# A change to a kernel

A Trainium2 kernel in raw Bass. Each change is traced through the code before it is run; then its result is given, and at the end why.

## The inputs

The reference program's inputs, by name, type and shape:

~~~text
x: float32 [8, 64, 512]
ctx_1024: float32 [8, 1601, 512]
mask_SxS2_ik0: int32 [64, 1601]
L0_xattn_Wq: float32 [512, 512]
L0_xattn_Wk: float32 [512, 512]
L0_xattn_Wv: float32 [512, 512]
L0_xattn_gru_wih: float32 [1536, 512]
L0_xattn_gru_whh: float32 [1536, 512]
L0_xattn_gru_bih: float32 [1536]
L0_xattn_gru_bhh: float32 [1536]
L0_xattn_slot_norm_w: float32 [512]
L0_xattn_input_norm_w: float32 [512]
L0_attn_ln_w: float32 [512]
L0_attn_ln_b: float32 [512]
L0_attn_A_log: float32 [512, 16]
L0_attn_B_mat: float32 [512, 16]
L0_attn_C_mat: float32 [512, 16]
L0_attn_D_vec: float32 [512]
L0_attn_out_w: float32 [512, 512]
L0_attn_out_b: float32 [512]
L0_attn_ln2_w: float32 [512]
L0_attn_ln2_b: float32 [512]
L0_attn_ffn1_w: float32 [2048, 512]
L0_attn_ffn1_b: float32 [2048]
L0_attn_ffn2_w: float32 [512, 2048]
L0_attn_ffn2_b: float32 [512]
L0_ffn_conv_w: float32 [512, 512, 3]
L0_ffn_conv_b: float32 [512]
L0_ffn_wqkv: float32 [1536, 512]
L0_ffn_bqkv: float32 [1536]
L0_ffn_wo: float32 [512, 512]
L0_ffn_bo: float32 [512]
L0_ffn_ln1_g: float32 [512]
L0_ffn_ln1_b: float32 [512]
L0_ffn_gate_w: float32 [512, 8]
L0_ffn_gate_b: float32 [8]
L0_ffn_w1: float32 [8, 512, 2048]
L0_ffn_b1: float32 [8, 2048]
L0_ffn_w2: float32 [8, 2048, 512]
L0_ffn_b2: float32 [8, 512]
L0_ffn_ln2_g: float32 [512]
L0_ffn_ln2_b: float32 [512]
L1_xattn_Wq: float32 [512, 512]
L1_xattn_bq: float32 [512]
L1_xattn_Wk: float32 [512, 512]
L1_xattn_bk: float32 [512]
L1_xattn_Wv: float32 [512, 512]
L1_xattn_bv: float32 [512]
L1_xattn_Wo: float32 [512, 512]
L1_xattn_bo: float32 [512]
L1_attn_Wq: float32 [512, 512]
L1_attn_bq: float32 [512]
L1_attn_Wk: float32 [512, 512]
L1_attn_bk: float32 [512]
L1_attn_Wv: float32 [512, 512]
L1_attn_bv: float32 [512]
L1_attn_Wo: float32 [512, 512]
L1_attn_bo: float32 [512]
L1_ffn_router_w: float32 [512, 8]
L1_ffn_w1: float32 [8, 512, 2048]
L1_ffn_w2: float32 [8, 2048, 512]
~~~

## The kernel

This version passes the check below. Parts that the changes do not touch are left out, as marked.

~~~python
import numpy as np
import concourse.bass as bass
from concourse import mybir
from contextlib import ExitStack, contextmanager
FP32, BF16, I32 = mybir.dt.float32, mybir.dt.bfloat16, mybir.dt.int32
FP32R = mybir.dt.float32r
ALU, ACT, AX = mybir.AluOpType, mybir.ActivationFunctionType, mybir.AxisListType
B, S, D = 8, 64, 512
T = B * S
P = 128
KC = D // P
M = 1601
MT = -(-M // P)
# ... lines 14 to 16 left out
H, HD = 16, 32
G = H // KC
E_, F = 8, 2048
# ... lines 20 to 22 left out
RING = 4
MB = MP // 4
NEG = -1e30
# ... lines 26 to 38 left out
    VAT[_k] = _n
    _n += _w
NVEC = _n
ROWS = [("gate_b", 8), ("bv3", D), ("bv4", D), ("bv5", D), ("iota_slot", D), ("iota_e", 4 * E_), ("in_last", 1)]
RAT, _n = {}, 0
for _k, _w in ROWS:
# ... lines 45 to 51 stand in the diff
class Steps:
    def __init__(self, sems, own_key, marks, new):
        self.sems, self.own_key, self.marks, self.new = sems, own_key, marks, new
        self.count, self.i, self.inside = {}, None, None
    def load(self, key, name=None, by=16):
        self.count[key] = self.count.get(key, 0) + by
# ... lines 58 to 60 left out
    def step(self, name=None, by=1):
        return self.load(self.own_key, name, by)
    def same(self, name, other=None):
        self.new.at[name] = self.new.at[other] if other else (self.own_key, self.count[self.own_key], self.inside)
    def done(self, name, back=0):
        key, n, loop = self.marks.at.get(name, (self.own_key, 1, None))
        per, reps = self.marks.per.get((loop, key), (0, 1))
        if loop is None:
            return self.sems[key], n
        if loop == self.inside:
            assert n - per * back >= 0, (name, n, per)
            return self.sems[key], n - per * back + self.i * per
        return self.sems[key], n + per * (reps - 1)
    def last(self, *names, back=0):
        last = {}
        for name in names:
            key, n, _ = self.marks.at.get(name, (self.own_key, 1, None))
            if n >= last.get(key, (0, None))[0]:
                last[key] = n, name
        return [self.done(name, back) for _, name in last.values()]
    def ahead(self, name, key, loop):
        self.new.at[name] = (key, self.count[key], loop)
    def own(self):
        n = self.count.get(self.own_key, 0)
        if self.inside is not None:
            n = n + self.i * self.marks.per.get((self.inside, self.own_key), (0, 1))[0]
        return self.sems[self.own_key], n
    @contextmanager
    def loop(self, eng, name, reps):
        before = dict(self.count)
# ... lines 91 to 104 left out
def build(nc, marks, new, t, stages=(1, 2, 3, 4, 5, 6)):
    ctx = ExitStack()
    with ctx:
        address = {}
        def sb(name, shape, dt=FP32):
            address[name] = nc.sbuf_base
            return ctx.enter_context(nc.sbuf_tensor(name, shape, dt))
        def part(name, of, k=0, n=D):
            return nc.alloc_sbuf_tensor_at(name, [P, KC, n], FP32R, offset=address[of] + round(4 * k * KC * D))
        X = sb("X", [P, KC, T])
        TS = [sb(f"T{k}", [P, KC, T]) for k in range(6)]
        ring = [sb(f"ring{s}", [P, KC, D]) for s in range(RING)]
        RA, RB, RC = (sb(n, [P, MT * D]) for n in ("RA", "RB", "RC"))
        n0 = HALF[0][1]
        CT = [RA[:, 0:KC * n0 * P].rearrange("p (c m) -> p c m", c=KC),
              RA[:, KC * n0 * P:KC * MP].rearrange("p (c m) -> p c m", c=KC)]
        CN = [RB[:, 0:n0 * D].rearrange("p (m d) -> p m d", d=D),
              RB[:, n0 * D:MT * D].rearrange("p (m d) -> p m d", d=D)]
        RA4 = [RA[:, k * 2048:(k + 1) * 2048].rearrange("p (c m) -> p c m", c=KC) for k in range(3)]
# ... lines 124 to 129 stand in the diff
        gw = sb("gw", [P, 2, KC, E_])
        kconv = sb("kconv", [P, KC, S])
        RN = sb("RN", [P, B, MT])
        bsum = sb("bsum", [P, 12])
        inws = sb("inws", [P, 4])
        rstd = sb("rstd", [P, T])
        misc = sb("misc", [P, 512])
# ... lines 137 to 151 left out
        SLH, SLL = part("state_high", "RA", 2), part("state_low", "T1")
        SNH, SNL = part("update_high", "T5"), part("update_low", "PTs")
# ... lines 154 to 158 left out
        PS = ctx.enter_context(nc.psum_tensor("PS", [P, 8, 512], FP32))
# ... lines 160 to 166 left out
        def bank(k, n=512):
            return PS[:, k, 0:n]
# ... lines 169 to 185 left out
        slot, before, place = {}, {}, 0
        last = [None] * RING
# ... lines 188 to 216 left out
        bank_reader = {}
        def linear_pe(pe, at, tag, terms, banks, outs, after=(), chunks=None):
            for due in at.last(*after):
                pe.wait_ge(*due)
            for n, oc in enumerate(outs):
                k = banks[n % len(banks)]
                if bank_reader.get(k):
                    pe.wait_ge(*at.done(bank_reader[k]))
                for a, (w, x) in enumerate(terms):
                    if n == 0:
                        pe.wait_ge(*at.done(w))
                    for c in range(KC):
                        if chunks and n == 0 and a == 0:
                            pe.wait_ge(*at.done(f"{chunks}.{c}"))
                        mm = pe.matmul(bank(k), wt(w)[:, c, oc * P:(oc + 1) * P], x[:, c, :],
                                          start=(a == 0 and c == 0), stop=(a == len(terms) - 1 and c == KC - 1))
                mm.then_inc(*at.step(f"{tag}.{oc}"))
                bank_reader[k] = f"{tag}.{oc}.out"
            for w, _ in terms:
                at.same(w + ".used")
# ... lines 237 to 270 left out
        def norm_mean(pe, at, tag, x, after, k0=0):
# ... lines 272 to 281 left out
        def norm_scale(pe, at, tag, k0=0):
# ... lines 283 to 298 left out
        def norm_dve(dve, at, tag, x, y, w=None, b=None, xc=None, k0=0):
# ... lines 300 to 325 left out
        A_ = PTs[:, :, :]
# ... lines 327 to 334 left out
        GRU = [("whh0", "r", 0, True, False), ("whh2", "gh", 4, True, True), ("wih0", "r", 0, False, True),
# ... lines 336 to 350 left out
        def s1_pool(pool, at):
# ... lines 352 to 376 left out
            for it in range(3):
                L, N = f"s1.{it}", f"s1.{it + 1}"
# ... lines 379 to 407 left out
        def s1_pe(pe, at):
# ... lines 409 to 444 left out
            for it in range(3):
                L = f"s1.{it}"
                def scores(b, h):
                    m0, mt = HALF[h]
                    w = mt * S
                    if h == 0:
                        pe.wait_ge(*at.done(f"{L}.qb.{b}"))
                    for u in (0, 1):
                        pe.wait_ge(*at.done(f"{L}.ct{h}.{u}.{b}"))
                    for j in (0, 1):
                        pe.wait_ge(*at.done(bank_reader[2 * h + j]))
                        for c in range(KC):
                            for u in (0, 1):
                                mm = pe.matmul(PS[u * S:(u + 1) * S, 2 * h + j, 0:w], QP[:, c, u * S:(u + 1) * S],
                                               CT1[u][h][:, c, j * w:(j + 1) * w], start=(c == 0), stop=(c == KC - 1))
                        bank_reader[2 * h + j] = f"{L}.S{h}.{b}.out"
                    mm.then_inc(*at.step(f"{L}.S{h}.{b}"))
# ... lines 462 to 514 left out
                def recurrent(k):
                    w, tag, banks, first, last = GRU[k]
                    xh, xl, ready = (SLH, SLL, "state") if w[:3] == "whh" else (SNH, SNL, "update")
# ... lines 518 to 561 left out
        def s1_act(act, at):
# ... lines 563 to 565 left out
            def merged_out(j, kcs):
                g = GATES[j]
                for kc in kcs:
# ... lines 569 to 571 left out
                    act.activation(SPARE[j][kc], bank(MBANK[j][kc]).rearrange("p (c k) -> p c k", c=KC), ACT.Copy,
                                   scale=v("in_w", kc)).then_inc(*at.step(f"s1.m{g}.{kc}.out"))
# ... lines 574 to 579 left out
            def squares(b, h):
# ... lines 581 to 598 left out
            for it in range(3):
# ... lines 600 to 622 left out
                def exps(b, h):
                    m0, mt = HALF[h]
                    x = A_[:, m0:m0 + mt, :]
                    act.wait_ge(*at.done(f"{L}.sub{h}.{b}"))
                    act.activation(x, x, ACT.Exp).then_inc(*at.step(f"{L}.exp{h}.{b}"))
# ... lines 628 to 712 left out
            dve.tensor_tensor(kconv[:, :, 0:1], kconv[:, :, 0:1], vec[:, VAT["D"]:VAT["D"] + 4].unsqueeze(2), ALU.add).then_inc(*at.step("s2.response"))
            dve.wait_ge(*at.own())
        def s1_dve(dve, at):
# ... lines 716 to 720 left out
            def squares(b, h):
                m0, mt = HALF[h]
                dve.wait_ge(*at.done(f"s1.0.cn{h}.1.{b}"))
                for m in range(m0, m0 + mt):
                    dve.wait_ge(*at.own())
                    dve.scalar_tensor_tensor(out=unused[2], in0=cn(1, m), scalar=1.0, in1=cn(1, m), op0=ALU.mult, op1=ALU.mult,
                                             accum_out=ssq[:, 1, m:m + 1]).then_inc(*at.step())
# ... lines 728 to 741 left out
            for it in range(3):
# ... lines 743 to 764 left out
                def weights(b, h):
                    m0, mt = HALF[h]
                    x, sm = A_[:, m0:m0 + mt, :], stat[2 + h]
# ... lines 768 to 783 left out
                def normalise(b):
                    dve.wait_ge(*at.done(f"{L}.den.{b}"))
                    dve.tensor_scalar(rden, PS[:, DBANK[b], 448:449], 1e-6, None, ALU.add).then_inc(*at.step(f"{L}.rd.{b}"))
                    dve.wait_ge(*at.own())
                    dve.reciprocal(rden, rden).then_inc(*at.step())
                    dve.wait_ge(*at.own())
                    if b:
                        dve.wait_ge(*at.done(f"{L}.UT.{b - 1}"))
                    dve.tensor_scalar(UN, bank(6), rden, None, ALU.mult).then_inc(*at.step(f"{L}.un.{b}"))
# ... lines 793 to 945 left out
        def split_dve(dve, at, tag, x):
            for c in range(KC):
                dve.wait_ge(*at.done(f"{tag}.high{c}"))
                dve.tensor_tensor(XL[:, c, :], x[:, c, :], XH[:, c, :].bitcast(FP32), ALU.subtract).then_inc(*at.step(f"{tag}.split"))
# ... lines 950 to 954 left out
        def s2_pool(pool, at):
            pool.wait_ge(*at.done("s2.decay"))
            pool.tensor_tensor(pw[:, 0], abc[:, 1], abc[:, 2], ALU.mult).then_inc(*at.step())
            for j in range(1, S):
                pool.wait_ge(*at.own())
                pool.tensor_tensor(pw[:, j], pw[:, j - 1], abc[:, 0], ALU.mult).then_inc(*at.step("s2.powers"))
            first_low_pool(pool, at, FFN)
        def s2_pe(pe, at):
# ... lines 963 to 978 left out
            for due in at.last("s2.split", *(f"s2.out.{c}.out" for c in range(KC))):
                pe.wait_ge(*due)
# ... lines 981 to 983 left out
        def s2_act(act, at):
# ... lines 985 to 989 left out
            for c in CONV_PE:
                act.wait_ge(*at.done(f"s2.lags.{c}.{S // LAGS - 1}"))
                n = pe_from[c] * S
                act.activation(Y2[:, c, n:T], bank(c)[:, n:T], ACT.Silu).then_inc(*at.step())
# ... lines 994 to 1000 left out
        def s2_dve(dve, at):
# ... lines 1002 to 1006 left out
            for c, b0, b1 in dve_shares:
                dve.tensor_scalar(Y2[:, c, b0 * S:b1 * S], N2[:, c, b0 * S:b1 * S], kconv[:, c, 0:1], None, ALU.mult).then_inc(*at.step("s2.conv"))
            for j in range(1, S):
                for c, b0, b1 in dve_shares:
                    dve.wait_ge(sems["vector_done"], at.count["vector_done"] - len(dve_shares) + 1)
                    dve.scalar_tensor_tensor(out=y[:, c, b0:b1, j:S], in0=xn[:, c, b0:b1, 0:S - j], scalar=kconv[:, c, j:j + 1],
                                                 in1=y[:, c, b0:b1, j:S], op0=ALU.mult, op1=ALU.add).then_inc(*at.step("s2.conv"))
            for c in range(KC):
                dve.wait_ge(*at.done(f"s2.out.{c}"))
                dve.scalar_tensor_tensor(out=R2[:, c, :], in0=bank(c), scalar=v("out_b", c), in1=R2[:, c, :],
                                             op0=ALU.add, op1=ALU.add).then_inc(*at.step(f"s2.out.{c}.out"))
            at.same("s2.res", "s2.out.3.out")
# ... lines 1019 to 1021 left out
            for c in range(KC):
                dve.tensor_tensor(X[:, c, :], X[:, c, :], R2[:, c, :], ALU.add).then_inc(*at.step())
            expert_dve(dve, at, "s2.ffn", FFN, TS[3])
            for c in range(KC):
                dve.wait_ge(*at.done(f"s2.ffn.y{c}"))
                dve.wait_ge(*at.own())
# ... lines 1028 to 1102 stand in the diff
                for g in range(KC):
                    act.wait_ge(*at.done(f"{tag}.T{bp}.{g}"))
# ... lines 1105 to 1151 stand in the diff
                if tt == 0:
                    pe.wait_ge(*at.done(w))
                for c in range(KC):
# ... lines 1155 to 1163 stand in the diff
        X3, Q3, K3, V3, O3 = TS[1], TS[2], TS[3], TS[4], TS[0]
        def MOE(k):
            return f"s3.moe.{EXPERT[k]}"
        PB = RA[:, 0:E_ * T].rearrange("p (e t) -> p e t", e=E_)
        gl = misc[:, 64:96].rearrange("p (a e) -> p a e", e=E_)
        gm, gs = misc[:, 96:100], misc[:, 100:104]
        gT = misc[0:E_, 0:0 + 512]
        ga = RC[:, 0:32].rearrange("p (a e) -> p a e", e=E_)
        gst = RC[:, 64:128]
        def gate_pe(pe, at, tag, x, w, after):
            for due in at.last(*after):
                pe.wait_ge(*due)
# ... lines 1176 to 1183 left out
        def gate_act(act, at, tag):
            act.wait_ge(*at.done(f"{tag}.sub"))
            act.activation(ga, ga, ACT.Exp).then_inc(*at.step(f"{tag}.exp"))
        def gate_dve(dve, at, tag, bias):
            ps = PS[:, 0, 0:32].rearrange("p (a e) -> p a e", e=E_)
            bc = lambda a: a.unsqueeze(2).broadcast_to([P, 4, E_])
            dve.wait_ge(*at.done(f"{tag}.logits"))
            if bias:
                dve.tensor_tensor(ga, ps, row("gate_b", E_).unsqueeze(1).broadcast_to([P, 4, E_]), ALU.add).then_inc(*at.step(f"{tag}.logits.out"))
            else:
                dve.tensor_copy(ga, ps).then_inc(*at.step(f"{tag}.logits.out"))
            dve.wait_ge(*at.own())
            dve.tensor_reduce(gst[:, 0:4], ga, AX.X, ALU.max).then_inc(*at.step())
            dve.wait_ge(*at.own())
            dve.tensor_tensor(ga, ga, bc(gst[:, 0:4]), ALU.subtract).then_inc(*at.step(f"{tag}.sub"))
            dve.wait_ge(*at.done(f"{tag}.exp"))
            dve.tensor_reduce(gst[:, 4:8], ga, AX.X, ALU.add).then_inc(*at.step())
            dve.wait_ge(*at.own())
            dve.reciprocal(gst[:, 4:8], gst[:, 4:8]).then_inc(*at.step())
            dve.wait_ge(*at.own())
            dve.tensor_tensor(ga, ga, bc(gst[:, 4:8]), ALU.mult).then_inc(*at.step(f"{tag}.probs"))
        def s3_pool(pool, at):
            if 2 in stages:
# ... lines 1207 to 1213 stand in the diff
            norm_pe(pe, at, "s3.ln", X, chunk_steps("s2.ffn.y", ".out") if 2 in stages else ["x"])
            for due in at.last("s3.padded", "s3.pad"):
                pe.wait_ge(*due)
            for oc in range(KC):
                if bank_reader.get(oc):
                    pe.wait_ge(*at.done(bank_reader[oc]))
# ... lines 1220 to 1223 left out
                        mm = pe.matmul(bank(oc), wt(f"s3.conv{k}")[:, c, oc * P:(oc + 1) * P], XPAD[:, c, :, k:k + S],
                                          start=(k == 0 and c == 0), stop=(k == 2 and c == KC - 1))
                mm.then_inc(*at.step(f"s3.cv.{oc}"))
                bank_reader[oc] = f"s3.cv.{oc}.out"
            for k in range(3):
                at.same(f"s3.conv{k}.used", "s3.cv.3")
# ... lines 1230 to 1237 stand in the diff
            pe.wait_ge(*at.done("s3.g.probs"))
            for tt in range(4):
                mm = pe.transpose(PS[0:E_, 1, tt * P:(tt + 1) * P], ga[:, tt, :], C["ident"])
            mm.then_inc(*at.step("s3.gT"))
            pe.wait_ge(*at.done("s3.gT.out"))
            for x in range(E_):
# ... lines 1244 to 1246 left out
                mm = pe.matmul(bank(k), C["ident"][0:E_, x:x + 1].broadcast_to([E_, P]), gT, start=True, stop=True)
                mm.then_inc(*at.step(f"s3.pb.{x}"))
            for due in at.last("s3.pb.6.out", "s3.pb.7.out", "s3.split"):
                pe.wait_ge(*due)
# ... lines 1251 to 1255 left out
        def s3_act(act, at):
# ... lines 1257 to 1265 left out
            act.activation(gT, PS[0:E_, 1, :], ACT.Copy).then_inc(*at.step("s3.gT.out"))
# ... lines 1267 to 1269 left out
            with at.loop(act, "s3.loop", E_) as i:
                expert_act(act, at, "s3.moe", MOE, ACT.Relu, lambda k: vec[:, bass.ds(i * 16 + (VAT["b1"] + k), 1)], TS[0], True)
            norm_act(act, at, "s3.ln2", "eps5", X3)
        def s3_dve(dve, at):
            norm_dve(dve, at, "s3.ln", X, TS[0], xc=TS[0])
# ... lines 1275 to 1282 stand in the diff
                                             op0=ALU.add, op1=ALU.add).then_inc(*at.step(f"s3.o.{c}.out"))
            dve.wait_ge(*at.own())
            norm_dve(dve, at, "s3.ln1", X3, X3, w="ln1_g", b="ln1_b", xc=X3)
            gate_dve(dve, at, "s3.g", True)
            split_dve(dve, at, "s3", X3)
# ... lines 1288 to 1290 left out
            with at.loop(dve, "s3.loop", E_) as i:
                expert_dve(dve, at, "s3.moe", MOE, TS[0])
                for c in range(KC):
                    dve.wait_ge(*at.done(f"s3.moe.y{c}"))
                    dve.wait_ge(*at.own())
                    dve.scalar_tensor_tensor(out=tmp[:, c, :], in0=bank(4 + c), scalar=vec[:, bass.ds(i * 4 + (VAT["b2"] + c), 1)],
                                                 in1=PB[:, i, :], op0=ALU.add, op1=ALU.mult).then_inc(*at.step(f"s3.moe.y{c}.out"))
                    dve.wait_ge(*at.own())
                    dve.tensor_tensor(acc[:, c, :], acc[:, c, :], tmp[:, c, :], ALU.add).then_inc(*at.step())
            dve.wait_ge(*at.own())
            dve.wait_ge(*at.done("s3.moe.y3"))
            for c in range(KC):
                dve.tensor_tensor(X3[:, c, :], X3[:, c, :], acc[:, c, :], ALU.add).then_inc(*at.step(f"s3.x5.{c}"))
# ... lines 1304 to 1307 left out
            for c in range(KC):
                dve.tensor_tensor(X[:, c, :], X[:, c, :], acc[:, c, :], ALU.add).then_inc(*at.step(f"x3.{c}"))
# ... lines 1310 to 1326 left out
        SCALE = HD ** -0.5
# ... lines 1328 to 1332 left out
        def s4_pool(pool, at):
# ... lines 1334 to 1336 left out
            for b in range(B):
                N, L = f"s4.{b}", f"s4.{b - 1}"
# ... lines 1339 to 1347 left out
                pool.tensor_tensor(CL[0][:, :, :], CT[0][:, :, :], CH[0][:, :, :].bitcast(FP32), ALU.subtract).then_inc(*at.step(f"{N}.low0"))
# ... lines 1349 to 1352 left out
        def s4_pe(pe, at):
            norm_pe(pe, at, "s4.ln", X, chunk_steps("x3.") if 3 in stages else ["x"])
            linear_pe(pe, at, "s4.q", [("s4.wq", N4)], (0, 1, 2, 3), range(KC), chunks="s4.ln.done")
            for due in at.last("s4.wk.low", "s4.wv.low", *(f"s4.q.{c}.out" for c in range(KC))):
                pe.wait_ge(*due)
            (wkh, wkl), (wvh, wvl) = W4["wk"], W4["wv"]
            def keys(b, h):
                N = f"s4.{b}"
# ... lines 1361 to 1378 left out
            def vals(b, h, js):
                N = f"s4.{b}"
# ... lines 1381 to 1396 left out
            def scores(b, g, h):
                N = f"s4.{b}"
                if g == 0 and h == 0:
                    pe.wait_ge(*at.done(f"{N}.qs"))
                    pe.wait_ge(*at.done("s4.pad"))
                    pe.wait_ge(*at.done(f"{N}.K1.7.out"))
                for turn, heads in enumerate(((0, 1, 2, 3), (1, 0, 3, 2))):
                    for a in heads:
                        q, jj = a // 2, (a % 2) ^ turn
                        if not turn and a % 2 == 0 and (g or h):
                            pe.wait_ge(*at.done(f"{N}.m{g}.0.{q}" if h else f"{N}.m{g - 1}.1.{q}"))
                        r, j = slice(a * HD, (a + 1) * HD), 2 * h + jj
                        mm = pe.matmul(PS[(a % 2) * S:(a % 2 + 1) * S, 2 * q + jj, 0:MB], QS[r, g, :], KT[r, g, j * MB:(j + 1) * MB],
                                       start=True, stop=True)
                        if turn and a % 2 == 0:
                            mm.then_inc(*at.step(f"{N}.S{g}.{h}.{q}"))
            def transposes(b, g, k, q):
                N = f"s4.{b}"
# ... lines 1415 to 1426 left out
            def values(b, g, k):
                N = f"s4.{b}"
                m0, n = TG[k]
                s = (g * NG + k) * 2
                if k == 0 and (g or b):
                    pe.wait_ge(*at.done(f"{N}.o{g - 1}.out" if g else f"s4.{b - 1}.o{KC - 1}.out"))
                for due in at.last(f"{N}.t{s}.out", f"{N}.t{s + 1}.out"):
                    pe.wait_ge(*due)
                for j in range(n):
                    for q in (0, 1):
                        f = (2 * g + q) * S
                        mm = pe.matmul(PS[q * S:(q + 1) * S, 6, 0:P], VT[:, m0 + j, f:f + S], turned[(s + q) % 4][:, j, :],
                                       start=(m0 + j == 0), stop=(m0 + j == MT - 1))
                mm.then_inc(*at.step(f"{N}.v{g}.{k}"))
# ... lines 1441 to 1468 left out
            N = f"s4.{B - 1}"
# ... lines 1470 to 1479 left out
        def s4_act(act, at):
# ... lines 1481 to 1489 left out
            def keys_out(b, h):
                N = f"s4.{b}"
# ... lines 1492 to 1500 left out
            def exps(b, g, q):
                N = f"s4.{b}"
                x = prob[2 * (g % 2) + q]
                act.wait_ge(*at.done(f"{N}.m{g}.1.{q}"))
                act.activation(x, x, ACT.Exp, bias=least4[g % 2][q][:, 1:2], scale=-1.0,
                               accum_out=total4[g % 2][q]).then_inc(*at.step(f"{N}.exp{g}.{q}"))
            def turn_out(b, s):
                to, of = turn_wait(act, at, b, s)
# ... lines 1509 to 1520 left out
        def s4_dve(dve, at):
            dve.wait_ge(*at.done("mask"))
# ... lines 1523 to 1526 left out
            dve.tensor_scalar(maskneg[:, :], keep, -NEG, NEG, ALU.mult, ALU.add).then_inc(*at.step())
            dve.tensor_reduce(flag, keep, AX.X, ALU.max).then_inc(*at.step("s4.flag"))
            norm_dve(dve, at, "s4.ln", X, N4, xc=N4)
            for w in ("wk", "wv"):
                dve.wait_ge(*at.done(f"s4.{w}.high"))
                dve.tensor_tensor(W4[w][1][:, :, :], wt(f"s4.{w}")[:, :, :], W4[w][0][:, :, :].bitcast(FP32), ALU.subtract).then_inc(*at.step(f"s4.{w}.low"))
            for c in range(KC):
                dve.wait_ge(*at.done(f"s4.q.{c}.out"))
            def maxima(b, g, h, q):
                N, a = f"s4.{b}", g % 2
                dve.wait_ge(*at.done(f"{N}.S{g}.{h}.{q}"))
                if h:
                    dve.wait_ge(*at.done(f"{N}.m{g}.0.{q}"))
                cols = slice(2 * h * MB, 2 * (h + 1) * MB)
                dve.tensor_tensor_reduce(out=prob[2 * a + q][:, cols].rearrange("p (j m) -> p j m", m=MB),
                                         in0=PS[:, 2 * q:2 * q + 2, 0:MB], in1=maskneg[:, cols].rearrange("p (j m) -> p j m", m=MB),
                                         scale=-SCALE, scalar=least4[a][q][:, 0:1] if h else 3e38, op0=ALU.add, op1=ALU.min,
                                         accum_out=least4[a][q][:, h:h + 1]).then_inc(*at.step(f"{N}.m{g}.{h}.{q}"))
            def normalise(b, g, q):
                x, sm = prob[2 * (g % 2) + q], total4[g % 2][q]
                dve.wait_ge(*at.done(f"s4.{b}.exp{g}.{q}"))
                dve.reciprocal(sm, sm).then_inc(*at.step())
                dve.wait_ge(*at.own())
                dve.tensor_scalar(x, x, sm, flag, ALU.mult, ALU.mult).then_inc(*at.step(f"s4.{b}.p{g}.{q}"))
            def values_in(b, h, js):
                N = f"s4.{b}"
                m0, mt = HALF[h]
                for j in js:
                    dve.wait_ge(*at.done(f"{N}.V{h}.{j}"))
                    dve.tensor_tensor(VT[:, m0 + j, :], bank(4 + (m0 + j) % 2), row("bv4", D), ALU.add).then_inc(*at.step(f"{N}.V{h}.{j}.out"))
                    if h == 0 and j < KC:
                        dve.wait_ge(*at.done(f"{N}.high1.{j}"))
                        dve.tensor_tensor(CL[1][:, j, :], CT[1][:, j, :], CH[1][:, j, :].bitcast(FP32), ALU.subtract).then_inc(*at.step(f"{N}.low1"))
            def turn_out(b, s):
                to, of = turn_wait(dve, at, b, s)
                dve.tensor_copy(to, of).then_inc(*at.step(f"s4.{b}.t{s}.out"))
            def out(b, g):
                N = f"s4.{b}"
                dve.wait_ge(*at.done(f"{N}.v{g}.{NG - 1}"))
                for q in (0, 1):
                    for r in (0, 1):
                        k = q * S + r * HD
                        dve.tensor_copy(O4[k:k + HD, g, b * S:(b + 1) * S], PS[k:k + HD, 6, r * S:(r + 1) * S]).then_inc(*at.step(f"{N}.o{g}.out"))
            for b in range(B):
# ... lines 1571 to 1584 left out
                for g in range(KC):
# ... lines 1586 to 1590 left out
                    if g + 1 < KC:
                        normalise(b, g + 1, 0)
                    turn_out(b, g * 2 * NG + BY_DVE[1])
                    if g + 1 < KC:
                        normalise(b, g + 1, 1)
                    out(b, g)
            for c in range(KC):
                dve.wait_ge(*at.done(f"s4.wo_.{c}"))
                dve.scalar_tensor_tensor(out=X[:, c, :], in0=bank(c), scalar=v("bo4", c), in1=X[:, c, :],
                                             op0=ALU.add, op1=ALU.add).then_inc(*at.step(f"s4.wo_.{c}.out"))
# ... lines 1601 to 1613 stand in the diff
                dve.tensor_tensor(tmp[:, c, :], bank(banks[c]), trig[:, 1, :], ALU.mult).then_inc(*at.step(f"{tag}.{c}.out"))
                dve.tensor_tensor(x[:, c, :], x[:, c, :], trig[:, 0, :], ALU.mult).then_inc(*at.step())
                dve.wait_ge(*at.own())
                dve.tensor_tensor(x[:, c, :], x[:, c, :], tmp[:, c, :], ALU.add).then_inc(*at.step(f"{tag}.done"))
        def s5_pool(pool, at):
            if 4 in stages:
                pool.wait_ge(*at.done("s4.S3.1.1"))
# ... lines 1621 to 1635 stand in the diff
            linear_out(act, at, "s5.q", (0, 1, 2, 3), range(KC), lambda ps, c: act.activation(Q5[:, c, :], ps, ACT.Identity, bias=v("bq5", c)))
            linear_out(act, at, "s5.k", (4, 5, 6, 7), range(KC), lambda ps, c: act.activation(K5[:, c, :], ps, ACT.Identity, bias=v("bk5", c)))
            attn_act(act, at, "s5.at")
        def s5_dve(dve, at):
            norm_dve(dve, at, "s5.ln", X, N5, xc=N5)
            dve.wait_ge(*at.done("trig"))
# ... lines 1642 to 1648 stand in the diff
                                             op0=ALU.add, op1=ALU.add).then_inc(*at.step(f"s5.o.{c}.out"))
            at.same("x5", "s5.o.3.out")
        N6, XT, SEL, SELG, SELT, EIN = TS[0], TS[1], TS[2], TS[3], TS[4], TS[5]
        YS = TS[1]
        EB = QB
# ... lines 1654 to 1658 left out
        def s6_pe(pe, at):
            norm_pe(pe, at, "s6.ln", X, chunk_steps("s5.o.", ".out") if 5 in stages else ["x"])
            gate_pe(pe, at, "s6.g", N6, 1, ["s6.ln.done"])
            for tt in range(4):
# ... lines 1663 to 1667 left out
                mm.then_inc(*at.step(f"s6.xt{tt}"))
# ... lines 1669 to 1676 left out
            for due in at.last("s6.sel", "s6.pos.out", *(f"s6.xt{k}.out" for k in range(4))):
                pe.wait_ge(*due)
# ... lines 1679 to 1688 left out
            for due in at.last(*(f"s6.ein{k}.out" for k in range(4)), *(f"s6.selt{k}.out" for k in range(4))):
                pe.wait_ge(*due)
# ... lines 1691 to 1802 left out
        def _(sync):
# ... lines 1804 to 1806 left out
            for name, tile in order:
# ... lines 1808 to 1831 left out
                else:
# ... lines 1833 to 1836 left out
                    with at.loop(sync, "s6.loop", E_ // 2 - 1) as i:
                        for n in range(AHEAD6, 2 * AHEAD6):
                            sync.wait_ge(*at.done(f"s6.w{n - AHEAD6}.used"))
                            sync.dma_start(wt6(n), t["experts6"][i, n]).then_inc(*at.load(home6[n % AHEAD6][1], f"s6.w{n}"))
                        for n in range(AHEAD6):
                            sync.wait_ge(*at.done(f"s6.w{n + AHEAD6}.used"))
                            sync.dma_start(wt6(n), t["experts6"][i + 1, n]).then_inc(*at.load(home6[n][1]))
                    for n in range(AHEAD6, 2 * AHEAD6):
                        sync.wait_ge(*at.done(f"s6.w{n - AHEAD6}.used"))
                        sync.dma_start(wt6(n), t["experts6"][E_ // 2 - 1, n]).then_inc(*at.load(home6[n % AHEAD6][1]))
            sync.wait_ge(*at.done(f"x{max(stages)}"))
            sync.dma_start(t["out"], X[:, :, :]).then_inc(*at.load("out_stored", "stored"))
            sync.wait_ge(sems["out_stored"], 16)
        @block.gpsimd
        def _(pool):
            at = Steps(sems, "pool_done", marks, new)
# ... lines 1853 to 1855 left out
            pool.dma_start(PR[:, 0, :].bitcast(I32), t["mask"]).then_inc(*at.load("mask_loaded", "mask"))
# ... lines 1857 to 1860 left out
        def _(act):
            at = Steps(sems, "scalar_done", marks, new)
            act.wait_ge(*at.done("x"))
            act.activation(rstd[:, 2 * P:2 * P + 1], C["ident"][:, 0:1], ACT.Copy).then_inc(*at.step(by=AHEAD))
# ... lines 1865 to 1868 left out
        def _(pe):
# ... lines 1870 to 1872 left out
            pe.matmul(bank(7, 1), C["ident"], C["ident"][:, 0:1], start=True, stop=True).then_inc(*at.step(by=AHEAD))
# ... lines 1874 to 1877 left out
        def _(dve):
            at = Steps(sems, "vector_done", marks, new)
            dve.wait_ge(*at.done("x"))
            dve.tensor_copy(idb[:, :], C["ident"]).then_inc(*at.step("idb", AHEAD))
# ... lines 1882 to 1887 left out
def layout(i):
# ... lines 1889 to 1909 left out
    eps = {"eps5": np.full((P, 1), 1e-5, np.float32), "eps6": np.full((P, 1), 1e-6, np.float32)}
    vecs = np.concatenate([eps[n] if n in eps else f(src[n]).reshape(-1, P).T for n, _ in VECS], axis=1)
    rep = lambda a: np.broadcast_to(a, (P, a.shape[-1]))
    rows = np.concatenate([rep(f(f0 + "gate_b")), rep(f(f0 + "bqkv")[2 * D:]), rep(f("L1_xattn_bv")), rep(f("L1_attn_bv")),
                           rep(np.arange(D, dtype=np.float32)), rep(np.tile(np.arange(E_, dtype=np.float32), 4)),
                           (np.arange(P)[:, None] < MLAST).astype(np.float32)], axis=1)
# ... lines 1916 to 1927 stand in the diff
    mask[:, :M] = np.concatenate([f("mask_SxS2_ik0")] * 2)
    return {
        "x": feat(f("x")), "ctxN": ctx.reshape(B, MT, P, D).transpose(0, 2, 1, 3),
        "ctxT": ctx.reshape(B, MP, KC, P).transpose(0, 3, 2, 1), "mask": mask,
        "tiles": np.stack([_tiles(w)[0] for w in tiles]),
        "experts3": experts(f(f0 + "w1"), f(f0 + "w2")),
        "experts6": experts(f("L1_ffn_w1"), f("L1_ffn_w2")).reshape(E_ // 2, 2, 8, P, KC, D).transpose(0, 2, 1, 3, 4, 5).reshape(E_ // 2, 16, P, KC, D),
        "vecs": vecs, "rows": rows, "gates": gates, "abc": abc,
        "squares": squares.transpose(1, 0, 2), "trig": np.stack([np.cos(ang), np.sin(ang)], axis=1),
# ... lines 1937 to 1953 left out
~~~

## The check

Each version is built for the chip and then run in the instruction-level simulator with its race detector on. The run must end, and the outputs must be finite and agree with the reference within bounds. A version can fail by a data race, a semaphore race, a deadlock, NaN or inf, wrong values, a read of memory that it has not written, or a refusal by the build. The simulator fills memory that was never written with NaN and refuses most reads of bytes that still belong to an earlier tile.

## Change 1, to the kernel above

~~~diff
--- before.py
+++ after.py
@@ -45,7 +45,7 @@
     RAT[_k] = _n
     _n += _w
 NROW = _n
-SQ = ["ident", "ones_d", "ones", "blockmask", "causal", "earlier", "rot"]
+SQ = ["ident", "ones_d", "ones", "causal0", "causal1", "earlier", "rot"]
 class Marks:
     def __init__(self):
         self.at, self.per = {}, {}
@@ -124,6 +124,7 @@
         RB4 = [RB[:, k * 2048:(k + 1) * 2048].rearrange("p (c m) -> p c m", c=KC) for k in range(3)]
         RC4 = [RC[:, k * 2048:(k + 1) * 2048].rearrange("p (c m) -> p c m", c=KC) for k in range(3)]
         sq = sb("sq", [P, len(SQ), P])
+        causal = sq[:, SQ.index("causal0"):SQ.index("causal0") + 2, :].rearrange("p a (b k) -> p (a b) k", k=S)
         C = {n: sq[:, k, :] for k, n in enumerate(SQ)}
         vec = sb("vec", [P, NVEC])
         rows = sb("rows", [P, NROW])
@@ -1028,75 +1029,57 @@
                 dve.scalar_tensor_tensor(out=X[:, c, :], in0=bank(4 + c), scalar=v("ffn2_b", c), in1=X[:, c, :],
                                              op0=ALU.add, op1=ALU.add).then_inc(*at.step(f"s2.ffn.y{c}.out"))
             at.same("x2", "s2.ffn.y3.out")
-        KBD = [RB4[0], RB4[1]]
         PT = RC4[1]
         probs = [x.rearrange("p c (h k) -> p (c h) k", k=P) for x in (RC4[0], RA4[0])]
-        least = [misc[:, 0:H], misc[:, 16:16 + H]]
+        raw5 = [RB[:, k * 1024:(k + 1) * 1024].rearrange("p (h k) -> p h k", k=S) for k in (0, 1)]
+        peak = [misc[:, 0:H], misc[:, 16:16 + H]]
         sums = [misc[:, 32:32 + H], misc[:, 48:48 + H]]
         probsT = PT.rearrange("p c (h k) -> p (c h) k", k=P)
         NBP = T // P
-        HALF_H = H // 2
-        def attn_pool(pool, at, tag, K, ready):
-            for x in KBD:
-                pool.memset(x[:, :, :], 0.0).then_inc(*at.step(f"{tag}.zero"))
-            pool.wait_ge(*at.own())
-            for due in at.last(*ready):
-                pool.wait_ge(*due)
-            for bp in range(1, NBP):
-                if bp >= 2:
-                    pool.wait_ge(*at.done(f"{tag}.S{bp - 2}"))
-                for a in range(G):
-                    pool.tensor_copy(KBD[bp % 2][a * HD:(a + 1) * HD, :, a * P:(a + 1) * P],
-                                        K[a * HD:(a + 1) * HD, :, bp * P:(bp + 1) * P]).then_inc(*at.step(f"{tag}.kb{bp}"))
-        def attn_pe(pe, at, tag, Q, V, ready):
-            def scores(bp):
-                pe.wait_ge(*at.done(f"{tag}.kb{bp}"))
-                for g in range(KC):
-                    if bp:
-                        pe.wait_ge(*at.done(f"{tag}.masked{bp - 1}.{g // 2}"))
-                    elif bank_reader.get(g):
-                        pe.wait_ge(*at.done(bank_reader[g]))
-                    mm = pe.matmul(bank(g), Q[:, g, bp * P:(bp + 1) * P], KBD[bp % 2][:, g, :], start=True, stop=True)
-                    if g % 2:
-                        mm.then_inc(*at.step(f"{tag}.S{bp}.{g // 2}"))
-                at.same(f"{tag}.S{bp}")
-            def values(bp):
-                for g in range(KC):
-                    pe.wait_ge(*at.done(f"{tag}.p{bp}.{g // 2}"))
-                    k = 4 + g % 3
+        def attn_pool(pool, at, tag):
+            for k, x in enumerate(probs):
+                pool.memset(x, 0.0).then_inc(*at.step(f"{tag}.zero{k}"))
+        def scores_pe(pe, at, tag, Q, K, bp):
+            if bp:
+                pe.wait_ge(*at.done(f"{tag}.raw{bp - 1}"))
+            else:
+                for k in range(G):
                     if bank_reader.get(k):
                         pe.wait_ge(*at.done(bank_reader[k]))
-                    for a in range(G):
-                        mm = pe.transpose(PS[:, k, a * P:(a + 1) * P], probs[bp % 2][:, G * g + a, :], C["ident"])
-                    mm.then_inc(*at.step(f"{tag}.T{bp}.{g}"))
-                    bank_reader[k] = f"{tag}.T{bp}.{g}.out"
-                if bank_reader.get(7):
-                    pe.wait_ge(*at.done(bank_reader[7]))
-                for g in range(KC):
-                    pe.wait_ge(*at.done(f"{tag}.T{bp}.{g}.out"))
-                    for a in range(G):
-                        h = G * g + a
-                        mm = pe.matmul(PS[a * HD:(a + 1) * HD, 7, g * P:(g + 1) * P], V[:, bp, h * HD:(h + 1) * HD],
-                                          probsT[:, h, :], start=True, stop=True)
-                mm.then_inc(*at.step(f"{tag}.O{bp}"))
-                bank_reader[7] = f"{tag}.O{bp}.out"
-            for due in at.last(*ready):
-                pe.wait_ge(*due)
-            scores(0)
-            scores(1)
-            for bp in range(NBP):
-                values(bp)
-                if bp + 2 < NBP:
-                    scores(bp + 2)
             for g in range(KC):
-                bank_reader[g] = f"{tag}.masked{NBP - 1}.1"
+                for a in range(G):
+                    r = slice(a * HD, (a + 1) * HD)
+                    for u in (0, 1):
+                        m = slice((2 * bp + u) * S, (2 * bp + u + 1) * S)
+                        mm = pe.matmul(PS[u * S:(u + 1) * S, a, g * S:(g + 1) * S], Q[r, g, m], K[r, g, m], start=True, stop=True)
+            mm.then_inc(*at.step(f"{tag}.S{bp}"))
+            if bp == NBP - 1:
+                bank_reader.update({k: f"{tag}.raw{bp}" for k in range(G)})
+        def values_of(pe, at, tag, V, bp):
+            for g in range(KC):
+                if g == 0:
+                    pe.wait_ge(*at.done(f"{tag}.p{bp}"))
+                k = 4 + g % 3
+                if bank_reader.get(k):
+                    pe.wait_ge(*at.done(bank_reader[k]))
+                for a in range(G):
+                    mm = pe.transpose(PS[:, k, a * P:(a + 1) * P], probs[bp % 2][:, G * a + g, :], C["ident"])
+                mm.then_inc(*at.step(f"{tag}.T{bp}.{g}"))
+                bank_reader[k] = f"{tag}.T{bp}.{g}.out"
+            if bank_reader.get(7):
+                pe.wait_ge(*at.done(bank_reader[7]))
+            for g in range(KC):
+                pe.wait_ge(*at.done(f"{tag}.T{bp}.{g}.out"))
+                for a in range(G):
+                    h = G * g + a
+                    mm = pe.matmul(PS[a * HD:(a + 1) * HD, 7, g * P:(g + 1) * P], V[:, bp, h * HD:(h + 1) * HD],
+                                      probsT[:, h, :], start=True, stop=True)
+            mm.then_inc(*at.step(f"{tag}.O{bp}"))
+            bank_reader[7] = f"{tag}.O{bp}.out"
         def attn_act(act, at, tag):
             def exps(bp):
-                for h in range(H):
-                    if h % HALF_H == 0:
-                        act.wait_ge(*at.done(f"{tag}.least{bp}.{h // HALF_H}"))
-                    act.activation(probs[bp % 2][:, h, :], probs[bp % 2][:, h, :], ACT.Exp, bias=least[bp % 2][:, h:h + 1],
-                                   accum_out=sums[bp % 2][:, h:h + 1]).then_inc(*at.step(f"{tag}.exp{bp}.{h // HALF_H}"))
+                act.wait_ge(*at.done(f"{tag}.sub{bp}"))
+                act.activation(raw5[bp % 2], raw5[bp % 2], ACT.Exp, scale=HD ** -0.5).then_inc(*at.step(f"{tag}.exp{bp}"))
             exps(0)
             exps(1)
             for bp in range(NBP):
@@ -1105,47 +1088,58 @@
                     if bp:
                         act.wait_ge(*at.done(f"{tag}.O{bp - 1}"))
                     act.activation(PT[:, g, :], bank(4 + g % 3), ACT.Copy).then_inc(*at.step(f"{tag}.T{bp}.{g}.out"))
-                if bp and bp + 1 < NBP:
-                    exps(bp + 1)
-        def attn_dve(dve, at, tag, K, ready, O, mask):
-            dve.wait_ge(*at.done(f"{tag}.zero"))
-            for due in at.last(*ready):
-                dve.wait_ge(*due)
-            for a in range(G):
-                dve.tensor_copy(KBD[0][a * HD:(a + 1) * HD, :, a * P:(a + 1) * P],
-                                K[a * HD:(a + 1) * HD, :, 0:P]).then_inc(*at.step(f"{tag}.kb0"))
+                if bp + 2 < NBP:
+                    exps(bp + 2)
+        def attn_dve(dve, at, tag, O, mask, values):
             def maxima(bp):
+                x, m = raw5[bp % 2], peak[bp % 2]
+                ps = PS[:, 0:G, 0:KC * S].rearrange("p a (g k) -> p a g k", k=S)
+                dve.wait_ge(*at.done(f"{tag}.S{bp}"))
                 if bp >= 2:
-                    dve.wait_ge(*at.done(f"{tag}.T{bp - 2}.3"))
-                for q in (0, 1):
-                    dve.wait_ge(*at.done(f"{tag}.S{bp}.{q}"))
-                    x, m = probs[bp % 2][:, q * HALF_H:(q + 1) * HALF_H, :], least[bp % 2][:, q * HALF_H:(q + 1) * HALF_H]
-                    dve.scalar_tensor_tensor(out=x, in0=PS[:, 2 * q:2 * q + 2, :].rearrange("p g (a k) -> p (g a) k", k=P),
-                                                 scalar=HD ** -0.5, in1=mask.unsqueeze(1).broadcast_to([P, HALF_H, P]),
-                                                 op0=ALU.mult, op1=ALU.add).then_inc(*at.step(f"{tag}.masked{bp}.{q}"))
+                    dve.wait_ge(*at.done(f"{tag}.p{bp - 2}"))
+                if mask:
+                    dve.tensor_tensor(x.rearrange("p (a g) k -> p a (g k)", a=G), PS[:, 0:G, 0:KC * S],
+                                      causal.rearrange("p g k -> p (g k)").unsqueeze(1).broadcast_to([P, G, KC * S]), ALU.add).then_inc(*at.step(f"{tag}.raw{bp}"))
                     dve.wait_ge(*at.own())
                     dve.tensor_reduce(m, x, AX.X, ALU.max).then_inc(*at.step())
                     dve.wait_ge(*at.own())
-                    dve.tensor_scalar(m, m, -1.0, None, ALU.mult).then_inc(*at.step(f"{tag}.least{bp}.{q}"))
+                    dve.tensor_tensor(x, x, m.unsqueeze(2).broadcast_to([P, H, S]), ALU.subtract).then_inc(*at.step(f"{tag}.sub{bp}"))
+                    return
+                dve.tensor_reduce(m.rearrange("p (a g) -> p a g", a=G), ps, AX.X, ALU.max).then_inc(*at.step())
+                dve.wait_ge(*at.own())
+                dve.tensor_tensor(x.rearrange("p (a g) k -> p a g k", a=G), ps,
+                                  m.rearrange("p (a g) -> p a g", a=G).unsqueeze(3).broadcast_to([P, G, KC, S]), ALU.subtract).then_inc(*at.step(f"{tag}.sub{bp}"))
+                at.same(f"{tag}.raw{bp}", f"{tag}.sub{bp}")
+            def normalise(bp):
+                x, sm = raw5[bp % 2], sums[bp % 2]
+                dve.wait_ge(*at.done(f"{tag}.exp{bp}"))
+                dve.tensor_reduce(sm, x, AX.X, ALU.add).then_inc(*at.step())
+                dve.wait_ge(*at.own())
+                dve.reciprocal(sm, sm).then_inc(*at.step())
+                dve.wait_ge(*at.own())
+                if bp >= 2:
+                    dve.wait_ge(*at.done(f"{tag}.T{bp - 2}.3"))
+                else:
+                    dve.wait_ge(*at.done(f"{tag}.zero{bp}"))
+                for u in (0, 1):
+                    r = slice(u * S, (u + 1) * S)
+                    dve.tensor_tensor(probs[bp % 2][r, :, r], x[r, :, :], sm[r, :].unsqueeze(2).broadcast_to([S, H, S]), ALU.mult).then_inc(*at.step(f"{tag}.p{bp}"))
             def out(bp):
                 dve.wait_ge(*at.done(f"{tag}.O{bp}"))
                 dve.tensor_copy(O[:, :, bp * P:(bp + 1) * P], PS[:, 7, :].rearrange("p (g k) -> p g k", k=P)).then_inc(*at.step(f"{tag}.O{bp}.out"))
             maxima(0)
+            values(0, 2)
             maxima(1)
+            values(2, 4)
             for bp in range(NBP):
-                for q in (0, 1):
-                    x, sm = probs[bp % 2][:, q * HALF_H:(q + 1) * HALF_H, :], sums[bp % 2][:, q * HALF_H:(q + 1) * HALF_H]
-                    dve.wait_ge(*at.done(f"{tag}.exp{bp}.{q}"))
-                    dve.reciprocal(sm, sm).then_inc(*at.step())
-                    dve.wait_ge(*at.own())
-                    dve.tensor_tensor(x, x, sm.unsqueeze(2).broadcast_to([P, HALF_H, P]), ALU.mult).then_inc(*at.step(f"{tag}.p{bp}.{q}"))
+                normalise(bp)
+                if bp + 2 < NBP:
+                    maxima(bp + 2)
                 if bp:
                     out(bp - 1)
-                    if bp + 1 < NBP:
-                        maxima(bp + 1)
             out(NBP - 1)
-        def values_pe(pe, at, tag, w, x, banks):
-            for tt in range(T // P):
+        def values_pe(pe, at, tag, w, x, banks, tts=range(T // P)):
+            for tt in tts:
                 k = banks[tt % len(banks)]
                 if bank_reader.get(k):
                     pe.wait_ge(*at.done(bank_reader[k]))
@@ -1155,9 +1149,10 @@
                     mm = pe.matmul(bank(k), x[:, c, tt * P:(tt + 1) * P], wt(w)[:, c, :], start=(c == 0), stop=(c == KC - 1))
                 mm.then_inc(*at.step(f"{tag}.{tt}"))
                 bank_reader[k] = f"{tag}.{tt}.out"
-            at.same(w + ".used", f"{tag}.3")
-        def values_dve(dve, at, tag, V, bias, banks):
-            for tt in range(T // P):
+            if tts[-1] == T // P - 1:
+                at.same(w + ".used", f"{tag}.3")
+        def values_dve(dve, at, tag, V, bias, banks, tts=range(T // P)):
+            for tt in tts:
                 dve.wait_ge(*at.done(f"{tag}.{tt}"))
                 dve.tensor_tensor(V[:, tt, :], bank(banks[tt % len(banks)]), row(bias, D), ALU.add).then_inc(*at.step(f"{tag}.{tt}.out"))
         XPAD = RC[:, 4200:4200 + KC * B * (S + 2)].rearrange("p (c b s) -> p c b s", c=KC, b=B)
@@ -1207,7 +1202,7 @@
                 pool.wait_ge(*at.done("x2"))
             pool.memset(XPAD[:, :, :, 0:1], 0.0).then_inc(*at.step())
             pool.memset(XPAD[:, :, :, S + 1:S + 2], 0.0).then_inc(*at.step("s3.pad"))
-            attn_pool(pool, at, "s3.at", K3, [f"s3.k.{c}.out" for c in range(KC)])
+            attn_pool(pool, at, "s3.at")
             with at.loop(pool, "s3.loop", E_) as i:
                 first_low_pool(pool, at, MOE)
         def s3_pe(pe, at):
@@ -1230,8 +1225,17 @@
             cv = [f"s3.cv.{c}.out" for c in range(KC)]
             linear_pe(pe, at, "s3.q", [("s3.wq", X3)], (4, 5, 6, 7), range(KC), cv)
             linear_pe(pe, at, "s3.k", [("s3.wk", X3)], (0, 1, 2, 3), range(KC))
-            values_pe(pe, at, "s3.v", "s3.wv", X3, (4, 5, 6, 7))
-            attn_pe(pe, at, "s3.at", Q3, V3, [f"s3.q.{c}.out" for c in range(KC)] + [f"s3.v.{c}.out" for c in range(4)])
+            for due in at.last(*(f"s3.q.{c}.out" for c in range(KC)), *(f"s3.k.{c}.out" for c in range(KC))):
+                pe.wait_ge(*due)
+            scores_pe(pe, at, "s3.at", Q3, K3, 0)
+            values_pe(pe, at, "s3.v", "s3.wv", X3, (4, 5, 6, 7), range(0, 2))
+            scores_pe(pe, at, "s3.at", Q3, K3, 1)
+            values_pe(pe, at, "s3.v", "s3.wv", X3, (4, 5, 6, 7), range(2, 4))
+            scores_pe(pe, at, "s3.at", Q3, K3, 2)
+            for bp in range(NBP):
+                values_of(pe, at, "s3.at", V3, bp)
+                if bp + 3 < NBP:
+                    scores_pe(pe, at, "s3.at", Q3, K3, bp + 3)
             linear_pe(pe, at, "s3.o", [("s3.wo", O3)], (0, 1, 2, 3), range(KC), ["s3.at.O3.out"])
             norm_pe(pe, at, "s3.ln1", X3, [f"s3.o.{c}.out" for c in range(KC)])
             gate_pe(pe, at, "s3.g", X3, 0, ["s3.ln1.done"])
@@ -1275,8 +1279,7 @@
             dve.wait_ge(*at.own())
             dve.tensor_copy(XPAD[:, :, :, 1:S + 1].rearrange("p c b s -> p (c b) s"),
                                 TS[0][:, :, :].rearrange("p c (b s) -> p (c b) s", s=S)).then_inc(*at.step("s3.padded"))
-            values_dve(dve, at, "s3.v", V3, "bv3", (4, 5, 6, 7))
-            attn_dve(dve, at, "s3.at", K3, [f"s3.k.{c}.out" for c in range(KC)], O3, C["blockmask"])
+            attn_dve(dve, at, "s3.at", O3, False, lambda a, b: values_dve(dve, at, "s3.v", V3, "bv3", (4, 5, 6, 7), range(a, b)))
             for c in range(KC):
                 dve.wait_ge(*at.done(f"s3.o.{c}"))
                 dve.scalar_tensor_tensor(out=X3[:, c, :], in0=bank(c), scalar=v("bo3", c), in1=X3[:, c, :],
@@ -1601,13 +1604,13 @@
             at.same("x4", "s4.wo_.3.out")
         N5, Q5, K5, V5, O5 = TS[0], TS[1], TS[2], TS[3], TS[4]
         trig = RC[:, 4200:4200 + 2 * T].rearrange("p (a s) -> p a s", a=2)
-        def rotate_pe(pe, at, tag, x, outs, banks):
-            for c in range(KC):
-                pe.wait_ge(*at.done(outs[c]))
-                if bank_reader.get(banks[c]):
-                    pe.wait_ge(*at.done(bank_reader[banks[c]]))
-                pe.matmul(bank(banks[c]), C["rot"], x[:, c, :], start=True, stop=True).then_inc(*at.step(f"{tag}.{c}"))
-                bank_reader[banks[c]] = f"{tag}.{c}.out"
+        def rotate_pe(pe, at, tag, x, of, cs, k0):
+            for c in cs:
+                pe.wait_ge(*at.done(f"{of}.{c}.out"))
+                if bank_reader.get(k0 + c):
+                    pe.wait_ge(*at.done(bank_reader[k0 + c]))
+                pe.matmul(bank(k0 + c), C["rot"], x[:, c, :], start=True, stop=True).then_inc(*at.step(f"{tag}.{c}"))
+                bank_reader[k0 + c] = f"{tag}.{c}.out"
         def rotate_dve(dve, at, tag, x, tmp, banks):
             for c in range(KC):
                 dve.wait_ge(*at.done(f"{tag}.{c}"))
@@ -1621,15 +1624,24 @@
             pool.dma_start(trig, t["trig"]).then_inc(*at.load("mask_loaded", "trig"))
             if 4 in stages:
                 pool.wait_ge(*at.done("s4.v3.3"))
-            attn_pool(pool, at, "s5.at", K5, ["s5.kr.done"])
+            attn_pool(pool, at, "s5.at")
         def s5_pe(pe, at):
             norm_pe(pe, at, "s5.ln", X, chunk_steps("s4.wo_.", ".out") if 4 in stages else ["x"])
             linear_pe(pe, at, "s5.q", [("s5.wq", N5)], (0, 1, 2, 3), range(KC), chunks="s5.ln.done")
-            linear_pe(pe, at, "s5.k", [("s5.wk", N5)], (4, 5, 6, 7), range(KC))
-            rotate_pe(pe, at, "s5.qr", Q5, [f"s5.q.{c}.out" for c in range(KC)], (0, 1, 2, 3))
-            rotate_pe(pe, at, "s5.kr", K5, [f"s5.k.{c}.out" for c in range(KC)], (4, 5, 6, 7))
-            values_pe(pe, at, "s5.v", "s5.wv", N5, (0, 1, 2, 3))
-            attn_pe(pe, at, "s5.at", Q5, V5, ["s5.qr.done"] + [f"s5.v.{c}.out" for c in range(4)])
+            for c in range(KC):
+                linear_pe(pe, at, "s5.k", [("s5.wk", N5)], (4 + c,), (c,))
+                rotate_pe(pe, at, "s5.qr", Q5, "s5.q", (c,), 0)
+            for c in range(KC):
+                rotate_pe(pe, at, "s5.kr", K5, "s5.k", (c,), 4)
+                values_pe(pe, at, "s5.v", "s5.wv", N5, (0, 1, 2, 3), range(c, c + 1))
+            pe.wait_ge(*at.done("s5.kr.done"))
+            scores_pe(pe, at, "s5.at", Q5, K5, 0)
+            scores_pe(pe, at, "s5.at", Q5, K5, 1)
+            scores_pe(pe, at, "s5.at", Q5, K5, 2)
+            for bp in range(NBP):
+                values_of(pe, at, "s5.at", V5, bp)
+                if bp + 3 < NBP:
+                    scores_pe(pe, at, "s5.at", Q5, K5, bp + 3)
             linear_pe(pe, at, "s5.o", [("s5.wo", O5)], (0, 1, 2, 3), range(KC), ["s5.at.O3.out"])
         def s5_act(act, at):
             norm_act(act, at, "s5.ln", "eps5", N5)
@@ -1642,7 +1654,7 @@
             rotate_dve(dve, at, "s5.qr", Q5, TS[4], (0, 1, 2, 3))
             rotate_dve(dve, at, "s5.kr", K5, TS[5], (4, 5, 6, 7))
             values_dve(dve, at, "s5.v", V5, "bv5", (0, 1, 2, 3))
-            attn_dve(dve, at, "s5.at", K5, ["s5.kr.done"], O5, C["causal"])
+            attn_dve(dve, at, "s5.at", O5, True, lambda a, b: None)
             for c in range(KC):
                 dve.wait_ge(*at.done(f"s5.o.{c}"))
                 dve.scalar_tensor_tensor(out=X[:, c, :], in0=bank(c), scalar=v("bo5", c), in1=X[:, c, :],
@@ -1916,12 +1928,11 @@
     gates = np.stack([f(f0 + "gate_w").reshape(KC, P, E_), f("L1_ffn_router_w").reshape(KC, P, E_)]).transpose(2, 0, 1, 3)
     abc = np.stack([f(a0 + n).reshape(KC, P, N_STATE) for n in ("A_log", "B_mat", "C_mat")]).transpose(2, 0, 1, 3).reshape(P, 3, -1)
     r = np.arange(P)
-    same = (r[:, None] // S) == (r[None] // S)
     rot = np.zeros((P, P), np.float32)
     rot[r[1::2], r[::2]] = -1
     rot[r[::2], r[1::2]] = 1
-    squares = np.stack([np.eye(P), np.full((P, P), 1 / D), np.ones((P, P)), np.where(same, 0, NEG),
-                        np.where(same & (r[None] <= r[:, None]), 0, NEG), r[:, None] < r[None], rot]).astype(np.float32)
+    squares = np.stack([np.eye(P), np.full((P, P), 1 / D), np.ones((P, P)), np.where(r[None] % S <= r[:, None] % S, 0, NEG), np.where(r[None] % S <= r[:, None] % S, 0, NEG),
+                        r[:, None] < r[None], rot]).astype(np.float32)
     ang = np.outer(np.arange(S, dtype=np.float32), (1.0 / np.float32(10000.0) ** (np.arange(0, HD, 2, dtype=np.float32) / HD)))
     ang = np.tile(ang[:, (r % HD) // 2].T, (1, B)).astype(np.float32)
     mask = np.zeros((P, MP), np.int32)
~~~

### Trace

1. Hunks, in order.
 - `SQ`: `blockmask`, `causal` become `causal0`, `causal1`; still 7 entries.
 - New view `causal` over those two squares.
 - Attention: `KBD`, `HALF_H`, `least` go; `raw5` in RB[0:2048], `peak` in misc[0:32] come. The pool now only zeroes `probs` (RC[0:2048], RA[0:2048]). Scores go to banks 0-3, columns 0-255; transposes to banks 4-6; values to bank 7.
 - `attn_act`, `attn_dve` get steps `sub`, `raw`, `exp`, `p` per `bp`.
 - `values_pe`, `values_dve` take `tts`.
 - s3 interleaves scores and values; s5 interleaves k, rotations and values.
 - Host: `squares` holds the causal square twice, and `same` goes.

2. Shapes. H=16, KC=4, G=4, S=64, so `raw5[k]` is 16*64 = 1024 columns; the two cover RB 0-1023 and 1024-2047. `causal` is [P,2,128] regrouped to [P,4,64], flattened to 256 and broadcast over 4. This matches `PS[:, 0:G, 0:KC * S]` and x as [P,4,256]. The host stack is eye, 1/D, ones, causal, causal, earlier, rot, in the order of `SQ`.

3. Do the scores land where the softmax expects them? For g, a, u the matmul takes 32 partitions at a*32, with 64 query columns as stationary and 64 key columns as moving. It writes partitions u*64.., bank a, columns g*64... So raw index is 4a+g. The true head is 4g+a. The transpose reads `probs[bp % 2][:, G * a + g, :]` into column block a of bank 4+g%3. It is copied to `PT[:, g, :]`, so `probsT[:, 4g+a, :]` is that head. Closed.

4. Can row tiles collide in PSUM? The Trainium skill's PSUM page says two TensorE writes from different row tiles into one bank and quadrant collide. Here row group a writes only bank a, for every g and u, and the two u values are disjoint column tiles. Each matmul has start and stop set, and no accumulation is left open, so cleared bits harm nothing. The single increment is on the last matmul; the skill's TensorE page states that matmuls complete in program order.

5. Block diagonality. The old mask put NEG outside the 64x64 blocks. The new code writes only `probs[bp % 2][r, :, r]` for u=0 and 1, and the other two blocks must be zero. `pool.memset(x, 0.0)` increments `zero0`, `zero1`, and `normalise` waits `zero{bp}` for bp 0 and 1. Trips 2 and 3 rewrite only the same blocks after waiting `T{bp - 2}.3`. The PE waits `p{bp}` before transposing. No unwritten block is read.

6. Softmax value. Without mask: the max of raw scores, subtraction, then `ACT.Exp, scale=HD ** -0.5`; the scale is positive, so this is the same softmax. With mask: scores plus 0 or -1e30, then the same; exp of about -1.8e29 is 0. Row 0 keeps key 0, so no sum is zero. `r[None] % S <= r[:, None] % S` has the query on rows, as the score output does.

7. Operand rules. In `normalise`, x[r] and sm[r] start at the same partition, 0 or 64, so the two SBUF inputs share a quadrant. The unmasked subtract has one PSUM input and one SBUF input, with three free dimensions. The masked add also has one PSUM input. PSUM is read only at fp32. The pool memset is on SBUF.

8. Trips in s3. PE: S0, v.0 and v.1 (banks 4, 5), S1 after raw0, v.2 and v.3 (banks 6, 7), S2 after raw1. DVE: `maxima(0)`, v.0.out, v.1.out, `maxima(1)`, v.2.out, v.3.out, `normalise(0)`. Neither queue waits on something placed later on the other.
 PE then: `values_of(0)`, S3 after raw2, `values_of(1)`. DVE: p0, `maxima(2)`, p1, `maxima(3)`, out(0), p2, out(1), p3, out(2), out(3). S3 needs raw2, whose S2 is already issued. `values_of(1)` needs p1 and, for bank 7, `O0.out`; out(0) follows maxima(3), whose S3 precedes it on PE.
 ACT: exp0, exp1, the T0 copies, exp2, the T1 copies, exp3. exp2 needs sub2 from maxima(2), reached after p0. exp3 needs sub3; p3 needs exp3, which needs T1, and T1 needs p1. No cycle.

9. Reuse. `raw5[0]` is rewritten by `maxima(2)` after the wait on `p0`; p0 also counts exp0 as read, since normalise waited for it. `sums[0]` is written again in normalise(2), after that same wait. Scores for bp+1 wait `raw{bp}`: unmasked it is an alias of `sub`, so both PSUM reads are done; masked it is the add, the only PSUM read.

10. The removed `ready` waits on PE. Q and K of s3 are covered by the explicit `at.last(*s3.q.*.out, *s3.k.*.out)`. V3 is written by DVE up to v.3.out, and p0 is a later increment on the same in-order engine, waited for at g == 0 of `values_of`. For s5, `s5.kr.done` comes after `s5.qr.done` on DVE and V5 precedes maxima(0).

11. s5 interleave. For c: k.c into bank 4+c, then qr.c into bank c after `s5.q.c.out`. Then kr.c into bank 4+c after `s5.k.c.out`, then v.c into bank c after `qr.c.out`. DVE does all of qr, all of kr, then v; kr.1 on PE does not wait for v.0.out, so nothing locks. `s5.wk.used` is set four times and the last call wins; wv's is set only when `tts[-1]` is 3. S0 waits the v.c.out readers of banks 0-3. T waits kr.0-2.out, O0 waits kr.3.out.

12. The zeroing moved from RB to RC[0:2048] and RA[0:2048], and earlier in time than the old first write of `probs`. Is anything live there? In s3 the pool has waited `x2`; XPAD is RC[4200:6312], PT is RC[2048:4096], so neither overlaps. `ga`, `gst` and `PB` are written after `s3.o`, hence after the last transpose. In s5 the pool waits `s4.v3.3`, presumably the last values matmul, and trig sits at RC 4200-5223. The s4 homes of `O4` and `prob`, the definition of that mark, and the norm scratch, are in left-out lines; no printed line shows a live overlap.

13. `peak` and `sums` fill misc[0:64]; `gT` over misc is written only after attention, and `gl` begins at 64.

14. Weighing. Indexing, softmax, banks and waits all close. The riskiest new access is the pool memset of `probs` in RA and RC. It is ordered before use by `dve.wait_ge(*at.done(f"{tag}.zero{bp}"))` and after earlier tenants by the `x2` and `s4.v3.3` waits; what remains is hidden tenants of RA and RC, which would show as a data race. The forecast is a pass.

Verdict before the run: it passes the check (chance of passing: 77 in 100).

### Result

The version passed the check. It also gave the right result on a Trainium2 chip.

## Why change 1 passed

A near version failed with a data race:

~~~text
RaceCondition: Single-core race (core 0)
WRITE(RB) without proper synchronization with prior op READ(RB) which is DVE instruction #1833, but this WRITE is only synchronized with DVE instructions through #1832.
Prior Instruction I-17244 : DVE TensorTensor wait:S[pool_done]>=95 out=[dt.float32@RC_set:[[6656, 64], [128, 16], [1, 64]]] in=[dt.float32@RB_set:[[6656, 64], [1, 1024]], dt.float32@misc_set+32:[[512, 64], [1, 16], [0, 64]]] op=AluOpType.mult  update:S[vector_done]++1
[cut]
~~~

From that version to this one:

~~~diff
--- before.py
+++ after.py
@@ -1096,4 +1096,6 @@
                 ps = PS[:, 0:G, 0:KC * S].rearrange("p a (g k) -> p a g k", k=S)
                 dve.wait_ge(*at.done(f"{tag}.S{bp}"))
+                if bp >= 2:
+                    dve.wait_ge(*at.done(f"{tag}.p{bp - 2}"))
                 if mask:
                     dve.tensor_tensor(x.rearrange("p (a g) k -> p a (g k)", a=G), PS[:, 0:G, 0:KC * S],
~~~

The easiest place to break is the reuse of `raw5`. `maxima(2)` writes `raw5[0]` in RB, which the two multiplies of `normalise(0)` read. Its wait on `S2` orders nothing there, since the PE issues those scores without waiting for `p0`. With a mask, the first write is the `causal` add, with no own wait in front.

`dve.wait_ge(*at.done(f"{tag}.p{bp - 2}"))` keeps it right, and is the only difference from the near version. In the message the prior DVE instruction #1833 (I-17244) reads RB and `misc_set+32`, which is `sums[0]`, writes RC at offset 0 and waits on `pool_done`. That is the u=0 multiply of `normalise(0)`; the write was ordered only through #1832, which is likely the reciprocal.

The message does not name the writer. It is likely the masked add of s5, because the unmasked branch has `dve.wait_ge(*at.own())` between its reduce and its write of `raw5`.

The rule behind the message is that the checker wants a semaphore wait or an explicit drain between a read and a later overwrite even on one engine. The Trainium skill's VectorE page measures only read-after-write as unsafe without a semaphore; whether this overwrite would corrupt data on a chip was not run.

The trace in hindsight. The forecast was right. Step 9 decided it: "rewritten by `maxima(2)` after the wait on `p0`" is exactly the line the near version lacks. Step 14 ranked the Pool memset of `probs` as the riskiest access, while the near version broke at `raw5`. Step 9 did not note that only the masked branch depends on the wait, because the other has an own wait first. Step 12 rested on left-out lines and on "presumably the last values matmul"; the pass shows no race between the memset and an earlier tenant in the simulated run.

To carry over. When a change alternates two scratch buffers between softmax passes on the Vector engine, check each branch for a semaphore wait between the last read of a buffer and its first overwrite two passes later. A wait that one branch happens to contain does not cover the other.
